# A change to a kernel

A Trainium2 kernel in raw Bass. Each change is traced through the code before it is run; then its result is given, and at the end why.

## The inputs

The reference program's inputs, by name, type and shape:

~~~text
x: float32 [2, 512, 1024]
ctx_4096: float32 [2, 1024, 1024]
g_xattn: float32 [1]
g_ffn: float32 [1]
L0_xattn_x1_scale: float32 [1]
L0_xattn_x1_zp: float32 [1]
L0_xattn_x2_scale: float32 [1]
L0_xattn_x2_zp: float32 [1]
L0_ffn_router_w: float32 [1024, 16]
L0_ffn_router_b: float32 [16]
L0_ffn_router_bias: float32 [16]
L0_ffn_ew1: float32 [16, 1024, 256]
L0_ffn_eb1: float32 [16, 256]
L0_ffn_ew2: float32 [16, 1024, 256]
L0_ffn_eb2: float32 [16, 256]
L0_ffn_ew3: float32 [16, 256, 1024]
L0_ffn_eb3: float32 [16, 1024]
L0_ffn_sw1: float32 [1024, 512]
L0_ffn_sb1: float32 [512]
L0_ffn_sw2: float32 [1024, 512]
L0_ffn_sb2: float32 [512]
L0_ffn_sw3: float32 [512, 1024]
L0_ffn_sb3: float32 [1024]
~~~

## The kernel

This version passes the check below. Parts that the changes do not touch are left out, as marked.

~~~python
import concourse.bass as bass
from concourse import mybir
from contextlib import ExitStack
F32, F16, I32, I16 = mybir.dt.float32, mybir.dt.float16, mybir.dt.int32, mybir.dt.int16
ALU = mybir.AluOpType
ACT = mybir.ActivationFunctionType
AX = mybir.AxisListType.X
P = 128
B, S, D = 2, 512, 1024
KC = D // P
NT = B * S // P
TB = NT // B
E, INTER = 16, 256
GROUPS = 4
SI = 2 * INTER
SC = SI // P
HC = INTER // P
# ... lines 18 to 29 left out
def build(nc, x, ctx_in, g_xattn, g_ffn, x1_scale, x1_zp, x2_scale, x2_zp, router_w, router_b, router_bias,
# ... lines 31 to 35 left out
    with es:
        def sb(name, shape, dt):
            return es.enter_context(nc.sbuf_tensor(name, shape, dt))
        sems = {}
        def sem(name):
            sems[name] = es.enter_context(nc.semaphore(name))
            return sems[name]
        X = sb("X", [P, NT, D], F32)
        areaT = sb("areaT", [P, 8192], F32)
        area2 = sb("area2", [P, 4096], F32)
        ring = sb("ring", [P, 4, D], F32)
        rows = sb("rows", [P, 2, D], F32)
        areaQ = sb("areaQ", [P, 3072], F32)
        wrow = sb("wrow", [P, 2, 2 * D], F16)
        areaW = sb("areaW", [P, 8192], F32)
        SW3 = sb("SW3", [P, 2, SC, D], F16)
# ... lines 52 to 58 left out
        XT = view(areaT, 0, 8192, F16, "p (h k t) -> p h k t", h=2, k=KC)
        Q2 = view(area2, 0, 4096, F16, "p (k n) -> p k n", k=KC)
        Q1T = view(areaQ, 0, 2048, F16, "p (j k t) -> p j k t", j=TB, k=KC)
        QB = view(areaQ, 2048, 1024, F16, "p (a n) -> p a n", a=2)
        CTX1 = areaT[:, :].rearrange("p (r n) -> p r n", r=2 * KC)[:, :, 256:512]
        CTX0 = view(areaT, 0, 8192, F32, "p (k n) -> p k n", k=KC)
        SW = view(areaW, 0, 8192, F16, "p (h c k n) -> p h c k n", h=2, c=2 * SC, k=KC)
        HT = view(areaH, 0, 2048, F16, "p (h c t) -> p h c t", h=2, c=SC)
# ... lines 67 to 70 left out
        W3X = view(areaW, 0, 2048, F16, "p (h c n) -> p h c n", h=2, c=HC)
        HX = view(areaW, 2048, 2048, F16, "p (h c t) -> p h c t", h=2, c=HC)
        S3 = wrow[:, 0, :].bitcast(F32)
        QI = sb("QI", [P, 4, D], I16)
# ... lines 75 to 79 left out
        B3b = sb("B3b", [P, D], F32)
        B3 = [wrow[:, 1, :].bitcast(F32), B3b[:, :]]
        W3B = ([view(areaW, 4096 + 1024 * i, 1024, F16, "p (h c n) -> p h c n", h=2, c=HC) for i in range(4)]
               + [w.rearrange("p (h c n) -> p h c n", h=2, c=HC)
                  for w in (wrow[:, 0, :], wrow[:, 1, :], B3b[:, :].bitcast(F16))])
        BLOCK = {name: i for i, name in enumerate(("B11", "B22", "B21", "T1", "T3", "T2", "T4"))}
        PIECE = {name: i for i, name in enumerate(("A11", "S1", "A12", "A22", "S3", "S2", "S4"))}
        PRODUCT = {"P1": ("A11", "B11"), "P2": ("A12", "B21"), "P3": ("S4", "B22"), "P4": ("A22", "T4"),
                   "P5": ("S1", "T1"), "P6": ("S2", "T2"), "P7": ("S3", "T3")}
        ebc = sb("ebc", [P, SLOTS + 1, 2, HC], F32)
        ebu = sb("ebu", [P, SLOTS + 1, HC], F32)
        RW32 = sb("RW32", [P, KC, E], F32)
        RW = sb("RW", [P, KC, 2, E], F16)
        rb = sb("rb", [P, 2, E], F32)
        sbT = sb("sbT", [P, 2, SC], F32)
# ... lines 95 to 97 left out
        cf = sb("cf", [P, 16], F32)
# ... lines 99 to 118 left out
        PS = es.enter_context(nc.psum_tensor("PS", [P, 8, 512], F32))
        def bank16(b):
            return PS[:, b, :].bitcast(F16).rearrange("p (k t) -> p k t", k=KC)
# ... lines 122 to 143 left out
        HB0 = [a[:, :, :].rearrange("p a n -> p (a n)").bitcast(F16).rearrange("p (c i w t) -> p c i w t", c=HC, i=8, w=2)
               for a in (rows, QI)]
        HB1 = view(area2, 0, 4096, F16, "p (h i w c t) -> p h c i w t", h=2, i=KC, w=2, c=HC)
        def pieces(b, h, c, lo, n):
            return (HB0[h][:, c, lo:lo + n, :, :] if b == 0 else HB1[:, h, c, lo:lo + n, :, :])
        def halves(ap):
            return ap.rearrange("p (i w t) -> p i w t", w=2, t=P)
        AT_BANK = (0, 4, 6, 2, 0, 2, 4, 6)
        SD_BANK = (0, 2, 4, 0)
        SU_BANK = (4, 6, 0, 4, 4, 2, 6, 4)
        EU_BANK = (6, 0, 2, 4, 6, 0, 2, 4)
        ORDER = (("P1", "P6", "P7", "P5", "P4", "P2", "P3"), ("P1", "Sh22", "P6", "P7", "P5", "P4", "P2", "P3"))
        EVICT = ("U1", "X11u", "X21u", "X21d", "X22d", "U2", "X22u", "X12u", "X21f", "X11f", "X12f")
        EVICT = (EVICT, ("X22s",) + EVICT)
# ... lines 158 to 164 stand in the diff
        def evict_no(b, name, pair):
# ... lines 166 to 171 stand in the diff
            WROW[TB + 2 + q] = ring[:, q, :].bitcast(F16)
        x_in = [sem(f"x_in{i}") for i in range(NT)]
        ring_in = [sem(f"ring_in{i}") for i in range(4)]
        c0_in = [sem(f"c0_in{i}") for i in range(KC)]
        c1_in = [sem(f"c1_in{i}") for i in range(4)]
        small_in, bias_in = sem("small_in"), sem("bias_in")
        sc_wide, sc_T, sc_rdy = sem("sc_wide"), sem("sc_T"), sem("sc_rdy")
        consts, ident_rdy, v_chain = sem("consts"), sem("ident_rdy"), sem("v_chain")
        coef1, tanh_rdy, mv_rdy, rstd_rdy = sem("coef1"), sem("tanh_rdy"), sem("mv_rdy"), sem("rstd_rdy")
        var_eps = sem("var_eps")
        x_int, x_q, q1_T, q1_rdy = sem("x_int"), sem("x_q"), sem("q1_T"), sem("q1_rdy")
        c_int, q2_rdy, s2_rdy, c1_rdy = sem("c_int"), sem("q2_rdy"), sem("s2_rdy"), sem("c1_rdy")
        r1_rdy, x_r1, coef2 = sem("r1_rdy"), sem("x_r1"), sem("coef2")
        q1t_in, xt_in = [sem("q1t_in0"), sem("q1t_in1")], [sem(f"xt_in{i}") for i in range(TB)]
        sw_hi, sw_lo = sem("sw_hi"), sem("sw_lo")
        sbr_in, sb_T, sbT_rdy = sem("sbr_in"), sem("sb_T"), sem("sbT_rdy")
        r1_done = sem("r1_done")
        at_done, at_read = sem("at_done"), sem("at_read")
        ln_xs, ln_hi, ln_lo = sem("ln_xs"), sem("ln_hi"), sem("ln_lo")
        tk_T, tk_hi, tk_lo = sem("tk_T"), sem("tk_hi"), sem("tk_lo")
        rw_hi, rw_lo = sem("rw_hi"), sem("rw_lo")
        su_done, su_silu, su_hf, su_hi, su_lo = sem("su_done"), sem("su_silu"), sem("su_hf"), sem("su_hi"), sem("su_lo")
        sd_done, sd_read = sem("sd_done"), sem("sd_read")
        lg_done, lg_read, lg_sub, lg_exp = sem("lg_done"), sem("lg_read"), sem("lg_sub"), sem("lg_exp")
        m_rdy, cnt_done, el_rdy = sem("m_rdy"), sem("cnt_done"), sem("el_rdy")
        gate_rdy, gate_T, gateT_rdy, gd_out, g_in = sem("gate_rdy"), sem("gate_T"), sem("gateT_rdy"), sem("gd_out"), sem("g_in")
        s3_in, b3_in, eb_in = sem("s3_in"), sem("b3_in"), [sem("eb_in0"), sem("eb_in1")]
        w12_in, w12_hi, w12_lo = [sem(f"w12_in{q}") for q in range(4)], sem("w12_hi"), sem("w12_lo")
        w3_in, w3_hi, w3_lo, w3_sum = [sem("w3_in0"), sem("w3_in1")], sem("w3_hi"), sem("w3_lo"), sem("w3_sum")
# ... lines 201 to 206 stand in the diff
        xw3_in, xw3_hi, xw3_lo = sem("xw3_in"), sem("xw3_hi"), sem("xw3_lo")
        xb_in, xg_rdy, xg_T, xgT_rdy = sem("xb_in"), sem("xg_rdy"), sem("xg_T"), sem("xgT_rdy")
        xgd_out, xg_in = sem("xgd_out"), sem("xg_in")
        xu_done, xu_silu, xu_gated = sem("xu_done"), sem("xu_silu"), sem("xu_gated")
        xu_hf, xu_hi, xu_lo = sem("xu_hf"), sem("xu_hi"), sem("xu_lo")
        xd_done, xd_read, x_fin, xy_out = sem("xd_done"), sem("xd_read"), sem("x_fin"), sem("xy_out")
        block = es.enter_context(nc.Block())
        CHUNKS = ([("sw", 0, c) for c in range(2 * SC)] + [("ctx", 1, k) for k in range(4, KC)]
                  + [("sw3", 0, c) for c in range(SC)])
        RING_AT = {c: r for r, c in enumerate(CHUNKS)}
# ... lines 217 to 232 left out
        def _(sp):
# ... lines 234 to 249 left out
            def load_chunk(r):
# ... lines 251 to 259 left out
                rs = slice(k * P, (k + 1) * P)
                src = ctx_in[b, rs, :] if kind == "ctx" else sw3[rs, :]
                sp.dma_start(ring[:, r % 4, :], src).then_inc(ring_in[r % 4], 16)
            for r in range(4):
                load_chunk(r)
            for i in range(TB, NT):
                sp.dma_start(X[:, i, :], x_t[i]).then_inc(x_in[i], 16)
            sp.dma_start(rb[:, 0, :], router_b.partition_broadcast(P)).then_inc(bias_in, 16)
            sp.dma_start(rb[:, 1, :], router_bias.partition_broadcast(P)).then_inc(bias_in, 16)
            sp.dma_start(RW32[:, :, :], router_w.rearrange("(k p) e -> p k e", p=P)).then_inc(bias_in, 16)
            def turn_q1(i):
# ... lines 271 to 276 stand in the diff
                sp.wait_ge(ln_lo, i + 1)
                sp.dma_start_transpose(XT[:, :, :, i * P:(i + 1) * P].rearrange("p h k t -> p (h k) t"), WROW[i])\
                    .then_inc(xt_in[i - TB], 16)
            sp.wait_ge(c_int, KC)
            for k in range(4):
                sp.dma_start(CTX1[:, 4 * k:4 * k + 4, :], ctx_in[1, k * P:(k + 1) * P, :].rearrange("p (a n) -> p a n", a=4))\
                    .then_inc(c1_in[k], 16)
            for r in range(4, 12):
                load_chunk(r)
            for i in range(TB, NT):
# ... lines 287 to 296 left out
            def load_bias_columns(e, j, signal):
                for w, b in enumerate((eb1, eb2)):
                    sp.dma_start(ebc[:, j, w, :], b[bass.ds(e, 1), :].rearrange("o (c p) -> p (o c)", p=P),
                                 allow_slow_non_contiguous=True).then_inc(signal, 16)
            def load_row(e, j, signal):
                sp.dma_start(B3[j], eb3[bass.ds(e, 1), :].to_broadcast([P, D])).then_inc(signal, 16)
# ... lines 303 to 320 left out
            for j, e in enumerate((e0, e1)):
# ... lines 322 to 328 left out
            for j, e in enumerate((e0, e1)):
                sp.wait_ge(w12_lo, 4 + 2 * j + 2)
                load_down(e, j, w3_in[j])
            def store(i, hs=slice(0, D)):
                sp.dma_start(out_rows[i * P:(i + 1) * P, hs], X[:, i, hs]).then_inc(y_out, 16)
            for b in range(B):
                for pair in range(2):
                    sp.wait_ge(y_rdy, evict_no(b, "X21f", pair))
                    store(TB * b + pair + 2)
                if b == 0:
# ... lines 339 to 350 stand in the diff
                    e = expert_of(a)
                    sp.wait_ge(xw3_lo, 2 * a - 4)
                    sp.sem_inc(further, 1)
                    sp.wait_ge(xd_read, 8 * a - 16)
                    sp.sem_inc(further, 1)
                    load_bias_columns(e, SLOTS, xb_in)
                    load_row(e, 1, xb_in)
                    sp.wait_ge(xgT_rdy, a - 1)
                    sp.sem_inc(further, 1)
                    sp.dma_start(gate_dram[0:NT, :], gateT[0:NT, :]).then_inc(xgd_out, 16)
# ... lines 361 to 374 left out
            sp.wait_ge(y_out, 16 * STORES)
# ... lines 376 to 422 left out
        def _(act):
# ... lines 424 to 427 left out
            nc.scalar.activation(cf[:, 13:14], mhalf[:, 0:1], ACT.Silu)
            act.wait_ge(sc_rdy, 1)
            nc.scalar.activation(cf[:, 0:2], sc6[:, 4:6], ACT.Tanh).then_inc(tanh_rdy, 1)
# ... lines 431 to 436 left out
            def quant_ctx(b, k):
# ... lines 438 to 450 left out
                nc.scalar.activation(dst, src, ACT.Relu, bias=cf[:, 12:13],
                                     scale=cf[:, 2:3]).then_inc(c_int, 1)
            def hi_chunk(kind, k):
# ... lines 454 to 457 left out
                else:
                    dst = SW3[:, 0, k, :]
                nc.scalar.activation(dst, ring[:, r % 4, :], ACT.Copy, scale=WS).then_inc(sw_hi, 1)
            def ln_rows(i):
# ... lines 462 to 466 left out
                nc.scalar.activation(WROW[i][:, 0:D], X[:, i, :], ACT.Identity, bias=lnB[:, i:i + 1],
# ... lines 468 to 471 left out
                                     scale=lnA[:, i:i + 1]).then_inc(ln_xs, 1)
            def evac_q1(i):
                act.wait_ge(q1_T, i + 1)
                nc.scalar.activation(Q1T[:, i, :, :], bank16(2 + i % 2), ACT.Copy).then_inc(q1_rdy, 1)
            def tk_hi_evac(i):
                act.wait_ge(tk_T, 2 * i + 1)
                nc.scalar.activation(XT[:, 0, :, i * P:(i + 1) * P], bank16(0), ACT.Copy).then_inc(tk_hi, 1)
            def tk_lo_evac(i):
                act.wait_ge(tk_T, 2 * i + 2)
                nc.scalar.activation(XT[:, 1, :, i * P:(i + 1) * P], bank16(1), ACT.Copy).then_inc(tk_lo, 1)
            def su_silu_of(u):
                act.wait_ge(su_done, u + 1)
                if u >= 2:
                    act.wait_ge(su_lo, u - 1)
                nc.scalar.activation(SA[:, u % 2, :], PS[:, SU_BANK[u], :], ACT.Silu,
                                     bias=sbT[:, 0, u % SC:u % SC + 1], scale=1.0 / UPS).then_inc(su_silu, 1)
            def su_hi_of(u):
                act.wait_ge(su_hf, u + 1)
                if u == SC:
                    act.wait_ge(sd_done, TB)
                nc.scalar.activation(HT[:, 0, u % SC, :], SA[:, u % 2, :], ACT.Copy, scale=HS / UPS).then_inc(su_hi, 1)
            def small_work():
                act.wait_ge(bias_in, 16 * 3)
                nc.scalar.activation(RW[:, :, 0, :], RW32[:, :, :], ACT.Copy, scale=WS).then_inc(rw_hi, 1)
# ... lines 496 to 551 left out
            def split_up_quarter(signal, count, got, j, q):
                act.wait_ge(signal, count)
                ks = slice(2 * q, 2 * q + 2)
                nc.scalar.activation(W12S[j][:, 0, ks, :], W12F[:, ks, :], ACT.Copy, scale=WS).then_inc(got, 1)
            def eu_silu_of(u):
# ... lines 557 to 564 left out
                nc.scalar.activation(SA[:, j, :], PS[:, EU_BANK[u], :], ACT.Silu, bias=ebc[:, j, 0, c:c + 1],
                                     scale=1.0 / UPS).then_inc(eu_silu, 1)
            def h_hi_of(g):
                b, c = g // 2, g % 2
                def high(piece, n, src):
                    nc.scalar.activation(pieces(b, 0, c, PIECE[piece], n), halves(src), ACT.Copy, scale=HS / UPS)\
# ... lines 571 to 579 left out
            def w3_high(name, src):
                nc.scalar.activation(W3B[BLOCK[name]][:, 0, :, :], src, ACT.Copy, scale=WS).then_inc(w3_hi, 1)
# ... lines 582 to 619 left out
            act.wait_ge(w3_lo, len(BLOCK))
            for b in range(B):
                for pair in range(2):
                    act.wait_ge(dn_done, step_no(b, "P1", pair))
                    if b:
                        act.wait_ge(y_rdy, evict_no(0, "X11u", pair))
                    nc.scalar.activation(U[:, pair, :], PS[:, bank_of(b, "P1", pair), :], ACT.Copy, scale=cf[:, 11:12])\
                        .then_inc(u0_rdy, 1)
            n = chosen(act)
            with act.If(n > SLOTS):
                act.wait_ge(dn_done, STEPS)
                with act.Fori(SLOTS, n) as a:
# ... lines 632 to 637 left out
                    for u in range(4):
                        act.wait_ge(xu_done, 4 * a - 8 + u + 1)
                        nc.scalar.activation(SA[:, u % 2, :], PS[:, 4 + 2 * (u % 2), :], ACT.Silu,
# ... lines 641 to 647 left out
                    for q in range(HC):
                        nc.scalar.activation(W3X[:, 0, q, :], W3F[0][:, q, :], ACT.Copy, scale=WS).then_inc(xw3_hi, 1)
        @block.vector
        def _(dve):
# ... lines 652 to 658 left out
            def bn(i):
# ... lines 660 to 663 left out
                v.tensor_scalar(lnV[:, i:i + 1], mv[:, i, 1:2], EPS, None, ALU.add).then_inc(mv_rdy, 1)
            def coefs(lo, n, scale_ap, scale, off_ap):
                sl = slice(lo, lo + n)
# ... lines 667 to 674 left out
                v.tensor_scalar(lnB[:, sl], lnB[:, sl], off_ap, None, ALU.add).then_inc(coef1, 1)
            def clamp_x(i):
# ... lines 677 to 681 left out
                v.tensor_scalar(QB[:, i % 2, :], QI[:, 2 + i % 2, :], QMAX, -HALF, ALU.min, ALU.add).then_inc(x_q, 1)
            def clamp_ctx(b, k):
# ... lines 684 to 686 left out
                v.tensor_scalar(Q2[:, k, :], QI[:, k % 2, :], QMAX, -HALF, ALU.min, ALU.add).then_inc(q2_rdy, 1)
# ... lines 688 to 690 left out
                ins = v.tensor_tensor(S2[:, :], Q2[:, 0, :] if k == 1 else S2[:, :], Q2[:, k, :], ALU.add)
# ... lines 692 to 695 left out
            def lo_chunk(kind, k):
                r = RING_AT[kind, 0, k]
                dve.wait_ge(sw_hi, (k if kind == "sw" else 2 * SC + k) + 1)
                if kind == "sw":
                    lo, hi = (SW[:, h, k, :, :].rearrange("p k n -> p (k n)") for h in (1, 0))
                else:
                    lo, hi = SW3[:, 1, k, :], SW3[:, 0, k, :]
                v.scalar_tensor_tensor(lo, ring[:, r % 4, :], WS, hi, ALU.mult, ALU.subtract).then_inc(sw_lo, 1)
            def row_terms(b):
                dve.wait_ge(r1_done, b + 1)
                v.tensor_scalar(r1[:, b * TB:(b + 1) * TB], PS[:, 3, 0:TB], cf[:, 7:8], cf[:, 6:7], ALU.mult, ALU.add)\
                    .then_inc(r1_rdy, 1)
            def shared_biases():
                dve.wait_ge(sb_T, 1)
                v.tensor_copy(sbT[:, 0, :], PS[:, 3, 8:8 + SC]).then_inc(sbT_rdy, 1)
                v.tensor_scalar(sbT[:, 1, :], PS[:, 3, 8 + SC:8 + 2 * SC], UPS, None, ALU.mult).then_inc(sbT_rdy, 1)
            def attend(i):
                dve.wait_ge(at_done, i + 1)
                pb = AT_BANK[i]
                v.scalar_tensor_tensor(X[:, i, :].rearrange("p (h n) -> p h n", h=2), PS[:, pb:pb + 2, :], cf[:, 4:5],
                                       X[:, i, :].rearrange("p (h n) -> p h n", h=2), ALU.mult, ALU.add)\
                    .then_inc(at_read, 1)
                dve.wait_ge(at_read, i + 1)
            def ln2_lo(i):
                dve.wait_ge(ln_xs, i + 1)
                dve.wait_ge(ln_hi, i + 1)
                v.tensor_tensor(WROW[i][:, D:2 * D], rows[:, i % 2, :], WROW[i][:, 0:D], ALU.subtract)\
                    .then_inc(ln_lo, 1)
            def su_gate(u):
                dve.wait_ge(su_silu, u + 1)
                v.scalar_tensor_tensor(SA[:, u % 2, :], PS[:, SU_BANK[u] + 1, :], sbT[:, 1, u % SC:u % SC + 1],
                                       SA[:, u % 2, :], ALU.add, ALU.mult).then_inc(su_hf, 1)
            def su_low(u):
                dve.wait_ge(su_hi, u + 1)
                v.scalar_tensor_tensor(HT[:, 1, u % SC, :], SA[:, u % 2, :], HS / UPS, HT[:, 0, u % SC, :], ALU.mult,
# ... lines 731 to 734 left out
            def sd_evac(i):
# ... lines 736 to 738 left out
                v.scalar_tensor_tensor(Xi, PS[:, pb:pb + 2, :], cf[:, 11:12], Xi, ALU.mult, ALU.add)\
# ... lines 740 to 754 left out
            def route():
                dve.wait_ge(lg_done, 1)
                dve.wait_ge(bias_in, 16 * 3)
                pl = PS[:, 7, 0:2 * P].rearrange("p (t h e) -> p t h e", t=NT, h=2)
                link(v.tensor_copy(lg, pl[:, :, 0, :]))
                v.tensor_tensor(lg, lg, pl[:, :, 1, :], ALU.add).then_inc(lg_read, 1)
                dve.wait_ge(lg_read, 1)
                link(v.scalar_tensor_tensor(lg, lg, 1.0 / UPS, over_tiles(rb[:, 0, :], E), ALU.mult, ALU.add))
# ... lines 763 to 765 left out
                link(v.tensor_reduce(m8, t1, AX, ALU.add))
                link(v.reciprocal(m8, m8))
                link(v.tensor_tensor(sco, t1, bc(m8, E), ALU.mult))
                link(v.tensor_tensor(sco, sco, over_tiles(rb[:, 1, :], E), ALU.add))
# ... lines 770 to 772 left out
                link(v.scalar_tensor_tensor(gm, go[0], -BIG, gm, ALU.mult, ALU.add))
                top1(go[1], gm, gt, GROUPS)
                link(v.tensor_tensor(go[0], go[0], go[1], ALU.add))
# ... lines 776 to 780 left out
                link(v.tensor_tensor(t2.rearrange(G4, g=GROUPS), t2.rearrange(G4, g=GROUPS), drop, ALU.add))
                top1(oh[0], t2, t1, E)
                link(v.scalar_tensor_tensor(t2, oh[0], -2.0 * BIG, t2, ALU.mult, ALU.add))
                top1(oh[1], t2, t1, E)
                link(v.tensor_tensor(t2, oh[0], oh[1], ALU.add))
                v.tensor_reduce(seen, t2.rearrange("p t e -> p e t"), AX, ALU.max).then_inc(m_rdy, 1)
                link(v.tensor_tensor(CE, sco, t2, ALU.mult))
            def list_experts():
# ... lines 789 to 791 left out
                link(v.tensor_scalar(sA[:, 8:], PS[:, 1, 0:E], 0.0, None, ALU.is_gt))
                link(v.tensor_copy(m16, sA[:, 8:]))
                src, dst = sA, sB
                for s in (1, 2, 4, 8):
                    link(v.tensor_tensor(dst[:, 8:], src[:, 8:], src[:, 8 - s:8 + E - s], ALU.add))
# ... lines 797 to 802 left out
                link(v.tensor_reduce(m16, pick[:, :, :], AX, ALU.add))
                v.tensor_copy(EL[:, :], m16).then_inc(el_rdy, 1)
            def gate_column(j, sel_row, link=link):
                link(v.tensor_tensor(spread, CE, sel_row.to_broadcast([P, NT, E]), ALU.mult))
                link(v.tensor_reduce(gate[:, j, :], spread, AX, ALU.add))
            def turned_gates(n, count_T, signal):
                dve.wait_ge(*count_T)
                v.tensor_copy(gateT[0:n, :], PS[0:n, 1, P:2 * P]).then_inc(signal, 1)
            def low_quarter(got, count, j, q, signal):
                dve.wait_ge(got, count)
                ks = slice(2 * q, 2 * q + 2)
                v.scalar_tensor_tensor(W12S[j][:, 1, ks, :], W12F[:, ks, :], WS, W12S[j][:, 0, ks, :], ALU.mult,
                                       ALU.subtract).then_inc(signal, 1)
            def w3_low(name, src):
                v_no = BLOCK[name] + 1
                dve.wait_ge(w3_hi, v_no)
                v.scalar_tensor_tensor(W3B[BLOCK[name]][:, 1, :, :], src, WS, W3B[BLOCK[name]][:, 0, :, :], ALU.mult,
# ... lines 820 to 823 left out
            def eu_gate(u):
                j, c = u % 2, u // 2 % 2
                dve.wait_ge(eu_gated, u + 1)
                v.scalar_tensor_tensor(SA[:, j, :], PS[:, EU_BANK[u] + 1, :], ebu[:, j, c:c + 1],
                                       SA[:, j, :], ALU.add, ALU.mult).then_inc(eu_hf, 1)
# ... lines 829 to 834 left out
            def h_sums(g):
                v.tensor_tensor(Ha2, Ha2, Hb2, ALU.add).then_inc(h_sum, 1)
# ... lines 837 to 840 left out
            def h_low(g):
                b, c = g // 2, g % 2
                def low(piece, n, src, no):
                    dve.wait_ge(h_hi, 4 * g + no)
                    lo = PIECE[piece]
                    v.scalar_tensor_tensor(pieces(b, 1, c, lo, n), halves(src), HS / UPS, pieces(b, 0, c, lo, n), ALU.mult,
# ... lines 847 to 851 left out
            def shared_row():
                dve.wait_ge(s3_in, 16)
                link(v.tensor_scalar(S3, S3, cf[:, 1:2], None, ALU.mult))
            def finish_rows(i):
                dve.wait_ge(ln_hi, i + 1)
                dve.wait_ge(b3_in, 32)
                link(v.scalar_tensor_tensor(X[:, i, :], X[:, i, :], r1[:, i:i + 1], S3, ALU.add, ALU.add))
                link(v.scalar_tensor_tensor(X[:, i, :], B3[0], tgate[:, 0, i:i + 1], X[:, i, :], ALU.mult, ALU.add))
                v.scalar_tensor_tensor(X[:, i, :], B3[1], tgate[:, 1, i:i + 1], X[:, i, :], ALU.mult, ALU.add)\
                    .then_inc(rows_fin, 1)
            def piece_of(b, row, half, pair):
                return X[:, TB * b + pair + 2 * row, half * 512:(half + 1) * 512]
            def from_bank(b, name, pair, dst, step, src, *earlier):
                dve.wait_ge(dn_done, step_no(b, step, pair))
                for e in earlier:
                    dve.wait_ge(y_rdy, evict_no(b, e, pair))
                v.scalar_tensor_tensor(dst, PS[:, bank_of(b, step, pair), :], cf[:, 11:12], src, ALU.mult, ALU.add)\
                    .then_inc(y_rdy, 1)
            def from_sum(b, name, pair, dst, u, *earlier):
# ... lines 871 to 876 stand in the diff
                x11, x12, x21, x22 = xs(0, 0), xs(0, 1), xs(1, 0), xs(1, 1)
                if b:
                    for p in range(2):
                        from_bank(b, "X22s", p, x22[p], "Sh22", x22[p])
                for p in range(2):
                    dve.wait_ge(u0_rdy, 2 * b + p + 1)
                    from_bank(b, "U1", p, U[:, 2 + p, :], "P6", U[:, p, :])
                for p in range(2):
                    from_sum(b, "X11u", p, x11[p], U[:, p, :])
                for p in range(2):
                    from_sum(b, "X21u", p, x21[p], U[:, 2 + p, :], "U1")
                for p in range(2):
                    from_bank(b, "X21d", p, x21[p], "P7", x21[p], "X21u")
                for p in range(2):
                    from_bank(b, "X22d", p, x22[p], "P7", x22[p])
                for p in range(2):
                    from_bank(b, "U2", p, U[:, 4 + p, :], "P5", U[:, 2 + p, :])
                for p in range(2):
                    from_sum(b, "X22u", p, x22[p], U[:, 4 + p, :], "X22d", "U2")
                for p in range(2):
                    from_sum(b, "X12u", p, x12[p], U[:, 4 + p, :])
                for p in range(2):
# ... lines 899 to 906 stand in the diff
            v.tensor_copy(scx[:, :], sc1[:, 0:1].to_broadcast([6, P])).then_inc(sc_wide, 1)
            dve.wait_ge(sc_T, 1)
            v.tensor_copy(sc6[:, 0:6], PS[:, 3, 16:22]).then_inc(sc_rdy, 1)
            dve.wait_ge(sc_rdy, 1)
            link(v.reciprocal(cf[:, 2:3], sc6[:, 2:3]))
            v.tensor_copy(cf[:, 12:13], sc6[:, 3:4]).then_inc(tanh_rdy, 1)
            link(v.reciprocal(cf[:, 3:4], sc6[:, 0:1]))
            coefs(0, 1, cf[:, 3:4], None, sc6[:, 1:2])
            dve.wait_ge(x_in[1], 16)
            bn(1)
            clamp_ctx(0, 0)
            clamp_x(0)
            coefs(1, 1, cf[:, 3:4], None, sc6[:, 1:2])
# ... lines 920 to 924 left out
            coefs(2, 1, cf[:, 3:4], None, sc6[:, 1:2])
            link(v.tensor_scalar(cf[:, 8:9], sc6[:, 1:2], -1.0, HALF, ALU.mult, ALU.add))
# ... lines 927 to 931 left out
            coefs(3, 1, cf[:, 3:4], None, sc6[:, 1:2])
# ... lines 933 to 936 left out
            link(v.tensor_scalar(C1[:, 0, :], onesh[:, :], cf[:, 8:9], None, ALU.mult))
            v.scalar_tensor_tensor(C1[:, 1, :], onesh[:, :], cf[:, 8:9], C1[:, 0, :], ALU.mult, ALU.subtract)\
                .then_inc(c1_rdy, 1)
            clamp_x(3)
            dve.wait_ge(tanh_rdy, 2)
            link(v.tensor_scalar(cf[:, 4:5], cf[:, 0:1], sc6[:, 0:1], sc6[:, 2:3], ALU.mult, ALU.mult))
            attend(0)
            bn(0)
            link(v.tensor_scalar(cf[:, 9:10], sc6[:, 3:4], -1.0, HALF, ALU.mult, ALU.add))
            link(v.tensor_scalar(cf[:, 7:8], cf[:, 4:5], cf[:, 9:10], None, ALU.mult))
# ... lines 947 to 954 stand in the diff
            lo_chunk("sw", 1)
            coefs(1, 1, None, XS, None)
            attend(2)
            lo_chunk("sw", 2)
            ln2_lo(1)
            lo_chunk("sw", 3)
            bn(2)
            coefs(2, 1, None, XS, None)
            attend(3)
            ln2_lo(2)
            bn(3)
            link(v.tensor_scalar(cf[:, 11:12], cf[:, 1:2], 1.0 / DNS, None, ALU.mult))
            coefs(3, 1, None, XS, None)
# ... lines 968 to 973 stand in the diff
            lo_chunk("sw", 5)
            coefs(TB, 2, cf[:, 3:4], None, sc6[:, 1:2])
            for i in range(TB + 2, NT):
                dve.wait_ge(x_in[i], 16)
                bn(i)
            su_gate(0)
            lo_chunk("sw", 6)
            coefs(TB + 2, 2, cf[:, 3:4], None, sc6[:, 1:2])
            lo_chunk("sw", 7)
            clamp_x(TB)
# ... lines 984 to 999 left out
            row_terms(1)
# ... lines 1001 to 1020 left out
            v.tensor_scalar(tgate[:, 0:SLOTS, :], gate[:, 0:SLOTS, :], cf[:, 1:2], None, ALU.mult).then_inc(gate_rdy, 1)
# ... lines 1022 to 1075 left out
            with dve.If(n > SLOTS):
                dve.wait_ge(y_out, 16 * STORES)
                with dve.Fori(SLOTS, n) as a:
# ... lines 1079 to 1084 left out
                    v.tensor_scalar(tgate[:, SLOTS, :], gate[:, SLOTS, :], cf[:, 1:2], None, ALU.mult).then_inc(xg_rdy, 1)
# ... lines 1086 to 1090 left out
                    for u in range(4):
                        dve.wait_ge(xu_gated, 4 * a - 8 + u + 1)
                        v.scalar_tensor_tensor(SA[:, u % 2, :], PS[:, 5 + 2 * (u % 2), :], ebu[:, SLOTS, u % 2:u % 2 + 1],
                                               SA[:, u % 2, :], ALU.add, ALU.mult).then_inc(xu_hf, 1)
                        dve.wait_ge(xu_hi, 4 * a - 8 + u + 1)
                        ts = slice(u // 2 * S, (u // 2 + 1) * S)
                        v.scalar_tensor_tensor(HX[:, 1, u % 2, ts], SA[:, u % 2, :], HS / UPS, HX[:, 0, u % 2, ts], ALU.mult,
                                               ALU.subtract).then_inc(xu_lo, 1)
                    for q in range(HC):
# ... lines 1100 to 1102 left out
                    for i in range(NT):
                        Xi = X[:, i, :].rearrange("p (h n) -> p h n", h=2)
                        dve.wait_ge(xd_done, 8 * a - 16 + i + 1)
                        linked(v.scalar_tensor_tensor(Xi, PS[:, 2 * (i % 2):2 * (i % 2) + 2, :], cf[:, 11:12], Xi, ALU.mult,
                                                      ALU.add))
                        v.scalar_tensor_tensor(X[:, i, :], B3[1], tgate[:, SLOTS, i:i + 1], X[:, i, :], ALU.mult, ALU.add)\
# ... lines 1109 to 1113 left out
        def _(pe):
            mm = nc.tensor.matmul
            pe.wait_ge(ident_rdy, 1)
            pe.wait_ge(sc_wide, 1)
            nc.tensor.transpose(PS[:, 3, 16:22], scx[:, :], idf[0:6, 0:6]).then_inc(sc_T, 1)
            pe.wait_ge(ident_rdy, 2)
            def transpose_q1(i):
                pe.wait_ge(x_q, i + 1)
                if i >= 2:
                    pe.wait_ge(q1_rdy, i - 1)
                if i == 1:
                    pe.wait_ge(sc_rdy, 1)
                for k in range(KC):
                    last = nc.tensor.transpose(bank16(2 + i % 2)[:, k, :], QB[:, i % 2, k * P:(k + 1) * P], idh[:, :])
                last.then_inc(q1_T, 1)
            def products(i, k):
                for h in range(2):
                    mm(PS[:, AT_BANK[i] + h, :], Q1T[:, i % TB, k, :], Q2[:, k, h * 512:(h + 1) * 512],
                       start=(k == 0), stop=False)
            def column_sums(i):
                for h in range(2):
                    for n in range(2):
                        last = mm(PS[:, AT_BANK[i] + h, :], C1[:, n, :], S2[:, h * 512:(h + 1) * 512], start=False,
# ... lines 1137 to 1154 stand in the diff
                if i:
                    pe.wait_ge(tk_hi, i)
                if i == 0:
                    pe.wait_ge(at_read, 1)
# ... lines 1159 to 1164 stand in the diff
                for k in range(KC):
                    last = nc.tensor.transpose(bank16(1)[:, k, :], WROW[i][:, D + k * P:D + (k + 1) * P], idh[:, :])
                last.then_inc(tk_T, 1)
            def shared_up(half, c, w, lo=0, hi=S):
                tk = slice(half * S + lo, half * S + hi)
                if c == 3:
                    pe.wait_ge(su_hf, half * SC + 1)
                if half == 0:
                    pe.wait_ge(*lo_done(2 * c + w))
                for k in range(KC):
                    for n, (wp, xp) in enumerate(((0, 0), (0, 1), (1, 0))):
                        last = mm(PS[:, SU_BANK[half * SC + c] + w, lo:hi], SW[:, wp, 2 * c + w, k, :],
                                  XT[:, xp, k, tk], start=(k == 0 and n == 0), stop=(k == KC - 1 and n == 2))
                if w == 1:
                    last.then_inc(su_done, 1)
            def first_blocks(i):
                tk = slice(i * P, (i + 1) * P)
                for c in range(2):
                    if i == 0:
                        pe.wait_ge(at_read, c + 2)
                    for w in range(2):
                        if i == 0:
                            pe.wait_ge(sw_hi, 2 * c + w + 1)
                        for k in range(KC):
                            for xp in range(2):
                                mm(PS[:, 4 + 2 * c + w, tk], SW[:, 0, 2 * c + w, k, :], XT[:, xp, k, tk],
# ... lines 1191 to 1193 left out
                for c in range(2):
                    for w in range(2):
                        pe.wait_ge(*lo_done(2 * c + w))
                        for k in range(KC):
                            last = mm(PS[:, 4 + 2 * c + w, tk], SW[:, 1, 2 * c + w, k, :], XT[:, 0, k, tk], start=False,
                                      stop=(k == KC - 1))
                    if i == TB - 1:
                        last.then_inc(su_done, 1)
            def shared_down(tile):
                pb, i = SD_BANK[tile], tile % TB
                for h in range(2):
                    hs = slice(h * 512, (h + 1) * 512)
                    for c in range(SC):
                        for n, (hp, wp) in enumerate(((0, 0), (1, 0), (0, 1))):
                            last = mm(PS[:, pb + h, :], HT[:, hp, c, i * P:(i + 1) * P], SW3[:, wp, c, hs],
                                      start=(c == 0 and n == 0), stop=(c == SC - 1 and n == 2))
                last.then_inc(sd_done, 1)
            def router(i):
                o = PS[:, 7, i * 2 * E:(i + 1) * 2 * E]
                for k in range(KC):
                    mm(o, XT[:, 0, k, i * P:(i + 1) * P], RW[:, k, :, :].rearrange("p h e -> p (h e)"),
                       start=(k == 0), stop=False)
                    last = mm(o[:, 0:E], XT[:, 1, k, i * P:(i + 1) * P], RW[:, k, 0, :], start=False,
                              stop=(k == KC - 1))
                if i == NT - 1:
                    last.then_inc(lg_done, 1)
            transpose_q1(0)
            transpose_q1(1)
            pe.wait_ge(q1_rdy, 1)
# ... lines 1223 to 1227 left out
            pe.wait_ge(q1_rdy, 2)
# ... lines 1229 to 1231 left out
                pe.wait_ge(q2_rdy, k + 1)
                products(0, k)
                products(1, k)
                if k == 6:
                    transpose_q1(2)
            pe.wait_ge(c1_rdy, 1)
            pe.wait_ge(s2_rdy, 1)
            column_sums(0)
            column_sums(1)
            transpose_q1(3)
# ... lines 1242 to 1254 stand in the diff
            for k in range(4, KC):
                products(TB - 1, k)
            column_sums(TB - 1)
            for i in range(TB):
                pe.wait_ge(tk_hi, i + 1)
                pe.wait_ge(tk_lo, i + 1)
                first_blocks(i)
            for c in range(2, SC):
                for w in range(2):
                    shared_up(0, c, w)
            row_sums(1)
            pe.wait_ge(q2_rdy, 2 * KC)
            pe.wait_ge(s2_rdy, 2)
            for i in range(TB, NT):
                if i == TB:
                    pe.wait_ge(su_hf, SC - 1)
                if i == TB + 1:
                    pe.wait_ge(r1_rdy, B)
# ... lines 1273 to 1279 left out
            for i in range(TB):
                pe.wait_ge(at_read, TB + (1, 2, 3, 1)[i])
# ... lines 1282 to 1285 left out
            pe.wait_ge(at_read, NT)
# ... lines 1287 to 1297 left out
            mm(PS[:, 1, 0:E], onesh[:, :], seen, start=True, stop=True).then_inc(cnt_done, 1)
# ... lines 1299 to 1301 left out
            nc.tensor.transpose(PS[0:SLOTS * NT, 1, P:2 * P], gate[:, 0:SLOTS, :].rearrange("p j t -> p (j t)"), idf[:, :])\
# ... lines 1303 to 1306 left out
            def expert_up(u):
# ... lines 1308 to 1318 left out
                for w in range(2):
                    cs = slice(w * INTER + c * P, w * INTER + (c + 1) * P)
                    for k in range(KC):
                        if k % 2 == 0 and u < 2 and w == 0:
                            pe.wait_ge(w12_lo, 4 * j + k // 2 + 1)
                        for n, (wp, xp) in enumerate(((0, 0), (0, 1), (1, 0))):
                            last = mm(PS[:, EU_BANK[u] + w, :], W12S[j][:, wp, k, cs], XT[:, xp, k, b * S:(b + 1) * S],
                                      start=(k == 0 and n == 0), stop=(k == KC - 1 and n == 2))
                last.then_inc(eu_done, 1)
            for u in range(8):
                expert_up(u)
            def free_bank(b, name, pair):
                s = step_no(b, name, pair) - 8
                for eb in range(B):
                    for step in ORDER[eb]:
                        if s == step_no(eb, step, pair):
                            if step == "P1":
                                pe.wait_ge(u0_rdy, 2 * eb + pair + 1)
                            else:
                                pe.wait_ge(y_rdy, evict_no(eb, READ_LAST[step], pair))
            def product(b, name, pair, shared=None):
                free_bank(b, name, pair)
                o = PS[:, bank_of(b, name, pair), :]
                if shared is not None:
                    tile, half = shared
                    for c in range(SC):
                        for n, (hp, wp) in enumerate(((0, 0), (1, 0), (0, 1))):
                            last = mm(o, HT[:, hp, c, tile * P:(tile + 1) * P], SW3[:, wp, c, half * 512:(half + 1) * 512],
                                      start=(c == 0 and n == 0), stop=(name == "Sh22" and c == SC - 1 and n == 2))
                if name != "Sh22":
                    piece, blk = PRODUCT[name]
                    for c in range(HC):
                        a = pieces(b, 0, c, PIECE[piece], 1), pieces(b, 1, c, PIECE[piece], 1)
                        for n, (hp, wp) in enumerate(((0, 0), (1, 0), (0, 1))):
# ... lines 1353 to 1358 stand in the diff
            for name in ("P1", "P6"):
                for pair in range(2):
                    product(0, name, pair)
            pe.wait_ge(eu_hf, 8)
            for name in ("P7", "P5", "P4", "P2", "P3"):
                for pair in range(2):
                    product(0, name, pair)
            pe.wait_ge(h_lo, 16)
            for pair in range(2):
                product(1, "P1", pair)
            for pair in range(2):
                product(1, "Sh22", pair, (pair + 2, 1))
            for name in ("P6", "P7", "P5"):
                for pair in range(2):
                    product(1, name, pair)
            for pair in range(2):
# ... lines 1375 to 1382 stand in the diff
                with pe.Fori(SLOTS, n) as a:
                    pe.wait_ge(xg_rdy, a - 1)
                    nc.tensor.transpose(PS[0:NT, 1, P:2 * P], gate[:, SLOTS, :], idf[:, :]).then_inc(xg_T, 1)
                    pe.wait_ge(xw_lo, 4 * a - 4)
                    for u in range(4):
                        if u >= 2:
                            pe.wait_ge(xu_hf, 4 * a - 8 + u - 1)
                        for w in range(2):
                            cs = slice(w * INTER + u % 2 * P, w * INTER + (u % 2 + 1) * P)
                            for k in range(KC):
                                for m, (wp, xp) in enumerate(((0, 0), (0, 1), (1, 0))):
                                    last = mm(PS[:, 4 + 2 * (u % 2) + w, :], W12S[0][:, wp, k, cs],
                                              XT[:, xp, k, u // 2 * S:(u // 2 + 1) * S], start=(k == 0 and m == 0),
                                              stop=(k == KC - 1 and m == 2))
                        last.then_inc(xu_done, 1)
# ... lines 1398 to 1400 left out
                    for i in range(NT):
                        if i >= 2:
                            pe.wait_ge(xd_read, 8 * a - 16 + i - 1)
                        for h in range(2):
                            for c in range(HC):
                                for m, (hp, wp) in enumerate(((0, 0), (1, 0), (0, 1))):
                                    last = mm(PS[:, 2 * (i % 2) + h, :], HX[:, hp, c, i * P:(i + 1) * P],
                                              W3X[:, wp, c, h * 512:(h + 1) * 512], start=(c == 0 and m == 0),
                                              stop=(c == HC - 1 and m == 2))
                        last.then_inc(xd_done, 1)
# ... lines 1411 to 1416 left out
def kernel(**inputs):
# ... lines 1418 to 1427 left out
    for i, (shape, dtype) in enumerate(_OUTS):
# ... lines 1429 to 1434 left out
~~~

## The check

Each version is built for the chip and then run in the instruction-level simulator with its race detector on. The run must end, and the outputs must be finite and agree with the reference within bounds. A version can fail by a data race, a semaphore race, a deadlock, NaN or inf, wrong values, a read of memory that it has not written, or a refusal by the build. The simulator fills memory that was never written with NaN and refuses most reads of bytes that still belong to an earlier tile.

## Change 1, to the kernel above

~~~diff
--- before.py
+++ after.py
@@ -158,7 +158,7 @@
         READ_LAST = {"P6": "U1", "P7": "X22d", "P5": "U2", "P4": "X21f", "P2": "X11f", "P3": "X12f", "Sh22": "X22s"}
         STEPS = 2 * (len(ORDER[0]) + len(ORDER[1]))
         EVICTIONS = 2 * (len(EVICT[0]) + len(EVICT[1]))
-        STORES = NT + 1
+        STORES = NT + 3
         U = ring[:, :, :].rearrange("p a n -> p (a n)").rearrange("p (u n) -> p u n", n=512)
         def step_no(b, name, pair):
             return 2 * len(ORDER[0]) * b + 2 * ORDER[b].index(name) + pair + 1
@@ -166,6 +166,7 @@
             return 2 * len(EVICT[0]) * b + 2 * EVICT[b].index(name) + pair + 1
         def bank_of(b, name, pair):
             return (6, 7, 0, 1, 2, 3, 4, 5)[(step_no(b, name, pair) - 1) % 8]
+        LAST_BANK = (6, 7, 0, 1, 2, 3, 4, 5)[STEPS % 8]
         WROW = [wrow[:, i % 2, :] for i in range(NT)]
         for q in range(2):
             WROW[2 + q] = SW3[:, 0, 2 * q:2 * q + 2, :].rearrange("p a n -> p (a n)")
@@ -201,6 +202,7 @@
         eu_done, eu_silu, eu_gated = sem("eu_done"), sem("eu_silu"), sem("eu_gated")
         eu_hf, h_sum, h_hi, h_lo = sem("eu_hf"), sem("h_sum"), sem("h_hi"), sem("h_lo")
         u0_rdy = sem("u0_rdy")
+        dn_first, y_first = sem("dn_first"), sem("y_first")
         dn_done, y_rdy, y_out, rows_fin = sem("dn_done"), sem("y_rdy"), sem("y_out"), sem("rows_fin")
         further, x_chain = sem("further"), sem("x_chain")
         xw_in, xw_hi, xw_lo = [sem(f"xw_in{q}") for q in range(4)], sem("xw_hi"), sem("xw_lo")
@@ -271,6 +273,7 @@
                 sp.wait_ge(x_q, i + 1)
                 if i == TB:
                     sp.wait_ge(at_done, TB)
+                    sp.wait_ge(r1_done, 1)
                 sp.dma_start_transpose(Q1T[:, i % TB, :, :], QB[:, i % 2, :]).then_inc(q1t_in[i % 2], 16)
             def turn_tokens(i):
                 sp.wait_ge(ln_hi, i + 1)
@@ -339,12 +342,15 @@
                     for pair in range(2):
                         sp.wait_ge(y_rdy, evict_no(b, "X12f", pair))
                         store(pair)
-            sp.wait_ge(y_rdy, evict_no(1, "X11f", 1))
-            store(TB + 1, slice(0, 512))
+            for pair in range(2):
+                sp.wait_ge(y_rdy, evict_no(1, "X11f", pair))
+                store(TB + pair, slice(0, 512))
             sp.wait_ge(y_rdy, evict_no(1, "X12f", 0))
-            store(TB)
+            store(TB, slice(512, D))
+            sp.wait_ge(y_first, 1)
+            store(TB + 1, slice(512, 768))
             sp.wait_ge(y_rdy, evict_no(1, "X12f", 1))
-            store(TB + 1, slice(512, D))
+            store(TB + 1, slice(768, D))
             with sp.If(n > SLOTS):
                 sp.wait_ge(dn_done, STEPS)
                 with sp.Fori(SLOTS, n) as a:
@@ -871,6 +877,14 @@
                 for e in earlier:
                     dve.wait_ge(y_rdy, evict_no(b, e, pair))
                 v.tensor_tensor(dst, dst, u, ALU.add).then_inc(y_rdy, 1)
+            def last_halves(x):
+                dve.wait_ge(y_rdy, evict_no(1, "X12u", 1))
+                dve.wait_ge(dn_first, 1)
+                v.scalar_tensor_tensor(x[:, 0:256], PS[:, bank_of(1, "P3", 1), 0:256], cf[:, 11:12], x[:, 0:256], ALU.mult,
+                                       ALU.add).then_inc(y_first, 1)
+                dve.wait_ge(dn_done, STEPS)
+                v.scalar_tensor_tensor(x[:, 256:512], PS[:, LAST_BANK, 0:256], cf[:, 11:12], x[:, 256:512], ALU.mult,
+                                       ALU.add).then_inc(y_rdy, 1)
             def evictions(b):
                 def xs(row, half):
                     return [piece_of(b, row, half, pair) for pair in range(2)]
@@ -899,8 +913,10 @@
                     from_bank(b, "X21f", p, x21[p], "P4", x21[p], "X21d")
                 for p in range(2):
                     from_bank(b, "X11f", p, x11[p], "P2", x11[p], "X11u")
-                for p in range(2):
+                for p in range(2 - b):
                     from_bank(b, "X12f", p, x12[p], "P3", x12[p], "X12u")
+                if b:
+                    last_halves(x12[1])
             dve.wait_ge(x_in[0], 16)
             bn(0)
             dve.wait_ge(small_in, 96)
@@ -947,8 +963,6 @@
             link(v.tensor_scalar(cf[:, 6:7], cf[:, 7:8], cf[:, 8:9], float(D), ALU.mult, ALU.mult))
             coefs(0, 1, None, XS, None)
             attend(1)
-            row_terms(0)
-            shared_biases()
             lo_chunk("sw", 0)
             ln2_lo(0)
             bn(1)
@@ -968,6 +982,8 @@
             dve.wait_ge(x_in[TB], 16)
             bn(TB)
             ln2_lo(3)
+            row_terms(0)
+            shared_biases()
             lo_chunk("sw", 4)
             dve.wait_ge(x_in[TB + 1], 16)
             bn(TB + 1)
@@ -1137,18 +1153,18 @@
                                   stop=(n == 1))
                 last.then_inc(at_done, 1)
             def row_sums(b):
-                if b == 0:
-                    pe.wait_ge(q1_rdy, TB)
-                else:
+                if b:
                     for j in range(2):
                         pe.wait_ge(q1t_in[j], 32)
-                    pe.wait_ge(at_read, TB)
+                    pe.wait_ge(r1_rdy, 1)
+                    pe.wait_ge(sbT_rdy, 2)
                 for j in range(TB):
                     for k in range(KC):
                         last = mm(PS[:, 3, j:j + 1], Q1T[:, j, k, :], onesh[:, 0:1], start=(k == 0), stop=(k == KC - 1))
                 last.then_inc(r1_done, 1)
             def bias_columns():
                 pe.wait_ge(sbr_in, 32)
+                pe.wait_ge(at_read, TB)
                 nc.tensor.transpose(PS[:, 3, 8:16], sbr[:, :], idf[0:8, 0:8]).then_inc(sb_T, 1)
             def transpose_tokens(i):
                 pe.wait_ge(ln_hi, i + 1)
@@ -1159,6 +1175,9 @@
                 for k in range(KC):
                     last = nc.tensor.transpose(bank16(0)[:, k, :], WROW[i][:, k * P:(k + 1) * P], idh[:, :])
                 last.then_inc(tk_T, 1)
+                if i == 2:
+                    bias_columns()
+                    row_sums(0)
                 pe.wait_ge(ln_lo, i + 1)
                 if i:
                     pe.wait_ge(tk_lo, i)
@@ -1242,13 +1261,8 @@
             pe.wait_ge(q1_rdy, 3)
             for k in range(KC):
                 products(2, k)
-                if k == 3:
-                    pe.wait_ge(q1_rdy, TB)
-                    bias_columns()
-                    row_sums(0)
             column_sums(2)
-            pe.wait_ge(r1_rdy, 1)
-            pe.wait_ge(sbT_rdy, 2)
+            pe.wait_ge(q1_rdy, TB)
             for k in range(4):
                 products(TB - 1, k)
             transpose_tokens(0)
@@ -1353,6 +1367,23 @@
                             last = mm(o, a[hp][:, 0, pair, :], W3B[BLOCK[blk]][:, wp, c, :],
                                       start=(shared is None and c == 0 and n == 0), stop=(c == HC - 1 and n == 2))
                 last.then_inc(dn_done, 1)
+            def last_product():
+                piece, blk = PRODUCT["P3"]
+                free_bank(1, "P3", 1)
+                for half, bank in enumerate((bank_of(1, "P3", 1), LAST_BANK)):
+                    if half:
+                        pe.wait_ge(y_rdy, evict_no(1, READ_LAST["P5"], 0))
+                    o, cs = PS[:, bank, 0:256], slice(half * 256, half * 256 + 256)
+                    for c in range(SC):
+                        for n, (hp, wp) in enumerate(((0, 0), (1, 0), (0, 1))):
+                            mm(o, HT[:, hp, c, P:2 * P], SW3[:, wp, c, 512 + half * 256:768 + half * 256],
+                               start=(c == 0 and n == 0), stop=False)
+                    for c in range(HC):
+                        a = pieces(1, 0, c, PIECE[piece], 1), pieces(1, 1, c, PIECE[piece], 1)
+                        for n, (hp, wp) in enumerate(((0, 0), (1, 0), (0, 1))):
+                            last = mm(o, a[hp][:, 0, 1, :], W3B[BLOCK[blk]][:, wp, c, cs], start=False,
+                                      stop=(c == HC - 1 and n == 2))
+                    last.then_inc(dn_done if half else dn_first, 1)
             pe.wait_ge(h_lo, 8)
             pe.wait_ge(w3_lo, len(BLOCK))
             pe.wait_ge(eu_hf, 6)
@@ -1375,8 +1406,8 @@
                 product(1, "P4", pair, (pair + 2, 0))
             for pair in range(2):
                 product(1, "P2", pair, (pair, 0))
-            for pair in range(2):
-                product(1, "P3", pair, (pair, 1))
+            product(1, "P3", 0, (0, 1))
+            last_product()
             n = chosen(pe)
             with pe.If(n > SLOTS):
                 pe.wait_ge(y_rdy, EVICTIONS)
~~~

### Trace

1. The diff in order.
 - Constants: `STORES = NT + 3`, `LAST_BANK`, new semaphores `dn_first` and `y_first`.
 - SP: `turn_q1(TB)` also waits on `r1_done`. The final stores are cut into five.
 - DVE: `last_halves` replaces the eviction of X12f, b=1, pair 1, on banks `bank_of(1,"P3",1)` and `LAST_BANK`. `row_terms(0)` and `shared_biases()` move from after `attend(1)` to after `ln2_lo(3)`; they read bank 3 and write `r1` and `sbT`.
 - PE: `row_sums` and `bias_columns` get new waits and move into `transpose_tokens(2)`. The waits on `r1_rdy` 1 and `sbT_rdy` 2 move from before `products(3)` to `row_sums(1)`. `last_product` replaces P3, pair 1.

2. Banks of the last product. `ORDER` has 7 and 8 names, so STEPS = 2·15 = 30. Step 29 (P3, pair 0) has index 28 % 8 = 4, bank 2. Step 30 has index 5, bank 3. `LAST_BANK` has index 30 % 8 = 6, bank 4. Three different banks, so the second half does not write where DVE reads the first.

3. Is bank 4 free? Its last user is the step of index 22, step 23: 14 + 2·4 + 0 + 1, P5 pair 0 of b=1. `READ_LAST["P5"]` is U2, and the added wait is `evict_no(1, READ_LAST["P5"], 0)`, the right eviction and pair. For bank 3, `free_bank(1,"P3",1)` takes s = 22, P7 pair 1, and waits for X22d pair 1. Both close. U2 and X22d come before the P3 evictions on DVE, and neither needs the last product, so no cycle arises.

4. Operands of `last_product`. `HT[..., P:2 * P]` is tile 1, as the old `(1, 1)` gave. SW3 columns are 512:768 and 768:1024; W3B columns are 0:256 and 256:512 of 512. Each output is 256 fp32 columns in one bank, starting at column 0. `start` is set once per half, in its own bank, so neither half clears the other's has_written bits.

5. Counts. The first half increments `dn_first`, the second `dn_done`, so `dn_done` still ends at 30. DVE waits `dn_first` 1, reads bank 3, increments `y_first`; then waits `dn_done` 30, reads bank 4, increments `y_rdy`. One `y_rdy` increment for X12f pair 1 keeps EVICTIONS right. `range(2 - b)` gives only p=0 for b=1.

6. Stores. Four X21f stores, two X12f stores for b=0, then two halves after X11f, one half of TB, and two quarters of TB+1: 11 = 8 + 3. Quarter 512:768 follows `y_first`; quarter 768:D follows the last `y_rdy`. DVE writes `x[:, 256:512]`, that is 768:1024, while 512:768 is being stored; they are disjoint. Closed.

7. Bank 3 at the earlier change. The hi transposes of tile 2 are followed by `bias_columns()`, which waits `at_read` ≥ 4. Tile 3's attention sits in banks 2 and 3, and `attend(3)` raises `at_read` to 4, so bank 3 has been read. The call of `transpose_tokens(2)` is not printed. Were it before `column_sums(3)` it would wait for `attend(3)` for ever; the `tk_hi` waits and the gap inside `first_blocks` leave room for it there, after `column_sums(3)`. No cycle is shown.

8. Does `products(3)` lose a guard? It writes banks 2 and 3, last evacuated by `evac_q1(2)` and `evac_q1(3)`; `pe.wait_ge(q1_rdy, TB)` now stands in front. Banks 4 to 7 in `first_blocks` keep `at_read` c+2, and bank 0 keeps `at_read` 1. Closed.

9. Q1T and the next user of bank 3. `row_sums(0)` now reads Q1T late, and SP's first overwrite at i = TB waits `r1_done` 1. `row_sums(1)` waits `r1_rdy` 1 and `sbT_rdy` 2, so bank 3 has been read. The dropped `at_read` wait is covered by the one in `bias_columns` on the same queue. `clamp_x(TB)`, which feeds `turn_q1(TB)`, comes after `row_terms(0)` on DVE anyway, so SP's new wait adds no cycle.

10. Who else relied on the removed PE wait? `sbT` is written by `shared_biases` on DVE and read on ACT by `su_silu_of`: `bias=sbT[:, 0, u % SC:u % SC + 1]`. Its waits for u=0 are only `act.wait_ge(su_done, 1)`. Before, PE passed `pe.wait_ge(sbT_rdy, 2)` ahead of `products(3)`, so any `su_done` carried that order to ACT. Now PE meets `sbT_rdy` only in `row_sums(1)`, after `su_done` 1 to 4.

11. Does `su_done` 1 still imply the write? It comes from `first_blocks(3)`, c=0. That waits `tk_lo` 4, which needs the lo transposes of tile 3, hence `ln_lo` 4 from `ln2_lo(3)`. `shared_biases()` is placed after `ln2_lo(3)`, just behind that increment. The weight waits `lo_done(0)` and `lo_done(1)` concern chunks 0 and 1, written on DVE before `ln2_lo(3)`; for c=1 they are chunks 2 and 3, also before. So this chain stops one call short of the `sbT` write.

12. Could another chain reach ACT? A `sw_lo` of 5 or a `coef1` from `coefs(TB, 2)` would be after `shared_biases` on DVE, and an ACT wait on either ahead of `su_silu_of(0)` would order the read. ACT's call order and some of its waits are left out. DVE's `su_gate(0)` stands after `lo_chunk("sw", 5)` and `coefs(TB, 2)`, but it follows the silu, so it proves nothing. The su_silu body itself is printed whole and holds no `sbT_rdy` wait.

13. Later u. For u=2, PE's `shared_up(0, 2, 0)` waits for chunk 4, whose `lo_chunk` follows `shared_biases`, so that `su_done` does carry the order. By `su_done` alone, only u=0 and u=1 are exposed. The actual times favour DVE: two small ops against transposes, an ACT evacuation and many matmuls. Values would then be right, and the fault would be a missing order, not wrong numbers.

14. Weighing. The tail split closes in banks, counts and stores; Q1T and bank 3 are guarded. The one place left open is ACT's read of `sbT[:, 0, 0:1]` against DVE's `tensor_copy(sbT[:, 0, :], ...)`: the printed waits end at `ln2_lo(3)`. The engines run independently and are ordered only by semaphores, as the Trainium skill's big-picture page states. The forecast is a data race on `sbT`, held with moderate confidence because an unprinted ACT wait could supply the order.

Verdict before the run: it fails with a data race (chance of passing: 42 in 100).

### Result

The version failed with a data race.

~~~text
RaceCondition: Single-core race (core 0)
READ(sbT) without proper synchronization with prior op WRITE(sbT) which is DVE instruction #102, but this READ is only synchronized with DVE instructions through #100.
Prior Instruction I-1079 : DVE TensorCopy wait:S[sb_T]>=1 out=[dt.float32@sbT_set:[[8, 128], [1, 4]]] in=[dt.float32@PS_set+1544:[[4096, 128], [1, 4]]]  update:S[sbT_rdy]++1
Current Instruction I-579 : ACT Activation wait:S[su_done]>=1 out=[dt.float32@SA_set:[[1024, 128], [1, 512]]] in=[dt.float32@PS_set+2048:[[4096, 128], [1, 512]], dt.float32@sbT_set:[[8, 128], [1, 1]], 0.00390625, 0] func=ActivationFunctionType.Silu  update:S[su_silu]++1
~~~

## Trying a fix

Steps 10 and 11 found this: PS+1544 is bank 3 column 8, DVE #102 the copy in `shared_biases`; PS+2048 is bank 4, unit 0's silu. `su_done` reaches only #100. ACT needs `sbT_rdy` 2, which through `su_silu` also covers `su_gate(0)` reading `sbT[:, 1]`.

~~~diff
--- before.py
+++ after.py
@@ -487,4 +487,6 @@
                 nc.scalar.activation(XT[:, 1, :, i * P:(i + 1) * P], bank16(1), ACT.Copy).then_inc(tk_lo, 1)
             def su_silu_of(u):
+                if u == 0:
+                    act.wait_ge(sbT_rdy, 2)
                 act.wait_ge(su_done, u + 1)
                 if u >= 2:
~~~

The wait puts both writes of `sbT` before unit 0's silu, and ACT's queue carries that to later units. No cycle is seen: PE issues `bias_columns` and `row_sums(0)` before `su_done` 1, and DVE reaches `shared_biases` before `su_gate(0)`. Only two increments of `sbT_rdy` are printed, so the count fits. The remaining risk is a second race in the split tail that this one hid; its banks and counts closed in the trace, so passing is likely. Chance of passing: 86 in 100.

The patched version passed the check.

The patched version passed the check, so the wait on `sbT_rdy` closes the reported race and no second fault appeared; it was not run on a chip. The patch cures the fault. It gives up only the freedom of unit 0's silu, and of the ACT work queued behind it, to start before both `sbT` writes; `products(TB - 1, k)` still runs without that wait. A count of 1 covers the reported read; the count of 2 also carries the order to `su_gate(0)`. That no cycle arises rested also on ACT's call order, which is left out; the passing run shows no deadlock.

## Why change 1 failed

The rule that decides the case is that engines are ordered only by semaphores; it is the Trainium skill's (big picture), and the message applies it. In the passing kernel `pe.wait_ge(sbT_rdy, 2)` came ahead of every `su_done` increment, so `act.wait_ge(su_done, u + 1)` also ordered ACT behind both writes of `sbT`. The missing order is a real hazard on a chip too; the change was not run on one.

The trace in hindsight. Steps 10 and 11 decided it, and the message confirms the pair they named. Step 11 is false in "stops one call short of the `sbT` write" and "just behind that increment": `row_terms(0)` lies between, so the write is in the second call on. These counts of steps 2 and 6 hold: 30 steps, banks 2, 3 and 4, 11 stores.

Step 10 follows only ACT; `su_gate` reads `sbT[:, 1, ...]` as well and had lost the cover of the same PE wait. The message names only the ACT read, and the printed code does not show whether another DVE wait covered this one. In the patched version the `su_silu` wait carries the order, because ACT waits for a count of 2.

Steps 7 and 12 rested on left-out lines. The result settles step 12: no unprinted ACT wait supplies the order. The trace named no second fault, and the run of the patched version showed none.

To carry over. When a wait is removed or moved later on one engine, list every access, on any engine, that took its order from that wait, directly or through a later semaphore, and check that each is still ordered by another path.
